# A change to a kernel

A Trainium2 kernel in raw Bass. Each change is traced through the code before it is run; then its result is given, and at the end why.

## The inputs

The reference program's inputs, by name, type and shape:

~~~text
L0_attn_x: float32 [2, 1024, 512]
L0_attn_wq: float32 [512, 512]
L0_attn_wk: float32 [512, 512]
L0_attn_wv: float32 [512, 512]
L0_attn_wo: float32 [512, 512]
L0_ffn_W_base: float32 [512, 512]
L0_ffn_b_base: float32 [512]
L0_ffn_W_router: float32 [8, 512]
L0_ffn_A_stack: float32 [8, 16, 512]
L0_ffn_B_stack: float32 [8, 512, 16]
~~~

## The kernel

This version passes the check below. Parts that the changes do not touch are left out, as marked.

~~~python
from contextlib import ExitStack
import numpy as np
import concourse.bass as bass
from concourse import mybir
F32 = mybir.dt.float32
F32R = mybir.dt.float32r
BF16 = mybir.dt.bfloat16
U32 = mybir.dt.uint32
ACT = mybir.ActivationFunctionType
ALU = mybir.AluOpType
AX = mybir.AxisListType
P = 128
B, S, D = 2, 1024, 512
H, HD = 32, 16
E, R = 8, 16
ER = E * R
KT = D // P
CHUNK = 512
CHUNKS = S // CHUNK
TPC = CHUNK // P
NCH = B * CHUNKS
QH = 4
NG = H // QH
ROUNDS = B * NG
GW = QH * HD
TT = S // P
PARTS = 3
SLOTS = 6
KROWS = SLOTS * HD
MROWS = KROWS + 2
THETA = 10000.0
EPS = 1e-5
SCALE = float(HD) ** -0.5
LORA_SCALE = 32.0 / R
MASKED = -1e30
RING = 3
FLIGHT = 2
PC = 4
TILES = B * TT
WEIGHT_TURNS = KT + 3
STAGED = 16 * (5 + KT)
def max_tasks():
    tasks = []
    for i in [*range(TPC, TT), *range(TPC)]:
        width = (i + 1) * P
        for part, w in enumerate([min(width, CHUNK)] + ([width - CHUNK] if width > CHUNK else [])):
            per = min(QH, CHUNK // w)
            per = 1 if per == 3 else per
            for h in range(0, QH, per):
                tasks.append((i, part, h, per, w))
    return tasks
def preln_block(nc, x, wq, wk, wv, wo, w_base, b_base, w_router, a_stack, b_stack, cos_t, sin_t, consts, out):
    tasks = max_tasks()
    NT = len(tasks)
    units = [(1, j) for j in range(TT)] + [(0, j) for j in range(TPC)]
    NU = len(units)
# ... lines 57 to 61 left out
    LATE = sum(t[0] >= TPC for t in tasks)
    extras, turn_of, given = {}, {}, 0
    for k, piece in enumerate(pieces_of_work):
        upto = NT * sum(spans[:k + 1]) // sum(spans)
        here = []
        for f in range(given, upto):
            here.append(f)
            if f == LATE + 2:
                here.append("M1")
        if piece == (TT + 1, 2):
            here.append("O0")
        given = upto
        extras[piece] = here
    extras["end"] = ["M0", "O1"]
    order = [e for here in extras.values() for e in here]
    turn_of = {e: k for k, e in enumerate(e for e in order if e not in ("O0", "O1"))}
    TURNS = len(turn_of)
    FIRST_TURNS = NT + 2
    BANKS = 3
    assert given == NT and RING % BANKS == 0
    with ExitStack() as ctx:
        def sb(name, shape, dt=F32):
            return ctx.enter_context(nc.sbuf_tensor(name, shape, dt))
        def sem(name):
            return ctx.enter_context(nc.semaphore(name))
# ... lines 87 to 94 left out
        bt_hl = sb("bt_hl", [P, 2, D], F32R)
        bias = sb("bias", [P, D])
        small = sb("small", [P, 280])
        mxp = sb("mxp", [P, QH, TPC, 2])
        nm = sb("nm", [P, CHUNKS, QH, TPC])
        mrow = sb("mrow", [P, CHUNKS, 2, P], BF16)
        rc = sb("rc", [P, CHUNKS, CHUNK // (2 * HD), 1])
        ident = cst[:, 0:P]
        iota = cst[:, 3 * P:3 * P + E]
        KB = 256
        def slicer(tensor):
            return lambda at, n: tensor[:, int(at * KB):int((at + n) * KB)]
        with ExitStack() as stage:
            def own(name, shape, dt=F32):
                return stage.enter_context(nc.sbuf_tensor(name, shape, dt))
# ... lines 110 to 122 left out
        att = sb("att", [P, B * KT, S])
        with ExitStack() as stage:
            region = slicer(stage.enter_context(nc.sbuf_tensor("arena2", [P, 92 * KB], F32)))
        qs = region(0, 24).bitcast(BF16).rearrange("p (s c h n) -> p s c h n", s=RING, c=CHUNKS, h=QH)
        ks = region(24, 24).bitcast(BF16).rearrange("p (s h n) -> p s h n", s=RING, h=QH)
        pr = region(48, 24).rearrange("p (s h n) -> p s h n", s=RING, h=QH)
        vs = region(72, 12).rearrange("p (s j h d) -> p s j h d", s=RING, j=TT, h=QH)
        ot, dn = (region(84 + 4 * k, 4).rearrange("p (c n) -> p c n", c=2) for k in range(2))
        with ExitStack() as stage:
            stage.enter_context(nc.sbuf_tensor("last_slot", [P, 8 * KB], F32))
            at_hl = stage.enter_context(nc.sbuf_tensor("at_hl", [P, FLIGHT, 2, KT, P], F32R))
            xnT_hl = stage.enter_context(nc.sbuf_tensor("xnT_hl", [P, FLIGHT, 2, KT, P], F32R))
            hT_hl = stage.enter_context(nc.sbuf_tensor("hT_hl", [P, FLIGHT, 2, P], F32R))
            region = slicer(stage.enter_context(nc.sbuf_tensor("arena3", [P, 17 * KB], F32)))
        x1, x1b, xn, y3 = (region(4 * k, 4).rearrange("p (u n) -> p u n", u=FLIGHT) for k in range(4))
        h3 = region(16, 1).rearrange("p (u n) -> p u n", u=FLIGHT)
        xr = v_all[:].rearrange("p j (b d) -> p j b d", b=B)
        xrf = v_all[:].rearrange("p j n -> p (j n)")
        ps = ctx.enter_context(nc.psum_tensor("ps", [P, 8, 512], F32))
        pieces = nc.dram_tensor("pieces", [2, PARTS, ROUNDS, QH, HD, S], BF16).ap()
        stats = small[:, 0:24].rearrange("p (t n) -> p t n", t=4)
        mv = small[:, 24:32].rearrange("p (t n) -> p t n", t=4)
        veps = small[:, 32:36]
        rstd = small[:, 36:40]
        mhalf = small[:, 40:44]
        top = small[:, 48:80].rearrange("p (u n) -> p u n", u=4)
# ... lines 149 to 169 left out
        m1_ready, rc_ready = sem("m1_ready"), sem("rc_ready")
# ... lines 171 to 178 left out
        ones_set, vs_ready = sem("ones_set"), sem("vs_ready")
        stack_loaded = [sem(f"stack_loaded{s}") for s in range(RING)]
        rows_loaded = [sem(f"rows_loaded{c}") for c in range(CHUNKS)]
        bank_filled, bank_emptied = sem("bank_filled"), sem("bank_emptied")
        late_reduced, nm_ready = sem("late_reduced"), sem("nm_ready")
        k_scores, exp_done, pv_done = sem("k_scores"), sem("exp_done"), sem("pv_done")
        o_copied, dn_ready, scaled, divided = sem("o_copied"), sem("dn_ready"), sem("scaled"), sem("divided")
        att_stored = [sem(f"att_stored{c}") for c in range(CHUNKS)]
        xr_loaded, tiles_there = sem("xr_loaded"), sem("tiles_there")
        ath_ready, atl_ready, wo_ready = sem("ath_ready"), sem("atl_ready"), sem("wo_ready")
        x1_ready, aggr3, eps3, rstd3, xn3 = (sem(n) for n in ("x1_ready", "aggr3", "eps3", "rstd3", "xn3"))
        xnT_ready, xnh_ready, xnl_ready, ar_ready = (sem(n) for n in ("xnT_ready", "xnh_ready", "xnl_ready", "ar_ready"))
        x1b_ready, gap_ready, ex_ready, h_ready = (sem(n) for n in ("x1b_ready", "gap_ready", "ex_ready", "h_ready"))
        hT_ready, hh_ready, hl_ready = sem("hT_ready"), sem("hh_ready"), sem("hl_ready")
        y_psum, y_read = sem("y_psum"), sem("y_read")
        y_stored = [sem(f"y_stored{u}") for u in range(FLIGHT)]
        TP, QK, VP = (0, 1), (2, 3, 4, 5), (6, 7)
        KS_BANK, RING_BANK, O_BANK = 0, 4, 7
        BASE, WO_BANK, XT_BANK, HT_BANK, AR_BANK = 0, 2, 4, 5, 6
        MAXIMA_DONE = BANKS + FIRST_TURNS + (ROUNDS - 1) * TURNS
        PV_DONE = RING + ROUNDS * NU
        ATT_ROUND = 16 * QH
        def turn(n, e):
            if isinstance(n, int) and n == -1:
                return e if e in range(NT) else NT + ("M1", "M0").index(e)
            return n * TURNS + (FIRST_TURNS + turn_of[e])
        def ring_bank(n, s, e):
            if isinstance(n, int):
                return RING_BANK + turn(n, e) % BANKS
            return RING_BANK + (FIRST_TURNS + s * TURNS + turn_of[e]) % BANKS
        def all_steps(eng, step):
            for t in range(FLIGHT):
                step(t, t)
            with eng.Fori(0, (TILES - 2 * FLIGHT) // FLIGHT) as i:
                for u in range(FLIGHT):
                    step(i * FLIGHT + FLIGHT + u, u)
            for t in range(TILES - FLIGHT, TILES + 2):
                step(t, t % FLIGHT)
        def has(t, ahead):
            return not isinstance(t, int) or 0 <= t + ahead < TILES
        def att_tile(t, u):
            return att[:, u * KT:(u + 1) * KT, bass.ds((t - u) * (P // B), P)]
        def weight_turn(g):
            bank = ps[:, TP[g % 2]]
            if g < KT:
                return wb_hl[:, :, g], bank
            if g == KT:
                return ar_hl[:, :, :, 0:ER], bank.rearrange("p (k n) -> p k n", k=KT)
            if g == KT + 1:
                return ar_hl[:, :, :, ER:ER + E], bank[:, 0:KT * E].rearrange("p (k n) -> p k n", k=KT)
            return bt_hl[:], bank
        def alone(eng):
            eng.sem_inc(carried, 1)
        block = ctx.enter_context(nc.Block())
        xrows = x.rearrange("b (c t p) d -> (b c) p t d", c=CHUNKS, p=P)
        @block.sync
        def _(sp):
            for done in (*stored, *y_stored):
                sp.sem_inc(done, 16)
            for done in att_stored:
                sp.sem_inc(done, ATT_ROUND)
            sp.dma_start(cst[:], consts).then_inc(consts_loaded, 16)
            sp.dma_start(xin, xrows[0]).then_inc(x_loaded, 16)
            for w, src in enumerate((wq, wk, wv)):
                sp.dma_start(w_raw[:, w], src.rearrange("(k p) n -> p k n", p=P)).then_inc(weights_loaded[w], 16)
                if w == 0:
                    sp.dma_start(cs[:, 0], cos_t).then_inc(tables_loaded, 16)
                    sp.dma_start(cs[:, 1], sin_t).then_inc(tables_loaded, 16)
            for k in range(NCH):
                b, c = k // CHUNKS, k % CHUNKS
                for m in range(2 * KT):
# ... lines 250 to 252 left out
                    row = b * NG * GW + (m % KT) * P
                    sp.dma_start(dst[row:row + P, :, c * CHUNK:(c + 1) * CHUNK], pc[:, t % PC]).then_inc(stored[t % PC], 16)
                    if m == 0 and k + 1 < NCH:
                        sp.wait_ge(tp_ready, TPC * (k + 1))
# ... lines 257 to 266 left out
            sp.wait_ge(v_copied, 2 + TPC * NCH)
            def load_round(n, s):
                for qk, dst, use in ((0, qs, (0, 0, 0, 1, 1, 2)), (1, ks, (0, 1, 2, 0, 1, 0))):
                    for slot, part in enumerate(use):
                        src = pieces[qk, part].rearrange("n h d t -> d n h t")[:, bass.ds(n, 1)].rearrange("d n h t -> d (n h) t")
                        if qk == 0:
                            src = src.rearrange("d h (c t) -> d c h t", c=CHUNKS)
                        sp.dma_start(dst[HD * slot:HD * (slot + 1), s], src).then_inc(stack_loaded[s], 16)
            def load_rows(n, s, c):
                sp.wait_ge(bank_emptied, BANKS + turn(n - 1, ("M0", "M1")[c]) + 1)
                for a in range(2):
                    sp.dma_start(qs[KROWS + a:KROWS + a + 1, s, c].rearrange("p h (i t) -> p (h i) t", t=P),
                                 mrow[0:QH * TPC, c, a, :]).then_inc(rows_loaded[c], 16)
            def pack_outputs(n, pair, half, cc):
                sp.wait_ge(divided, 2 * n + cc + 1)
                for h in range(QH):
                    row = half * GW + h * HD
                    dst = att[row:row + HD, bass.ds(pair, 1), cc * CHUNK:(cc + 1) * CHUNK].rearrange("p o n -> p (o n)")
                    sp.dma_start(dst, ot[2 * HD * h:2 * HD * h + HD, cc]).then_inc(att_stored[cc], 16)
            def sp_round(n, u, pair):
                load_rows(n + 1, (u + 1) % RING, 1)
                pack_outputs(n, pair, u % 2, 0)
                load_rows(n + 1, (u + 1) % RING, 0)
                pack_outputs(n, pair, u % 2, 1)
                sp.wait_ge(pv_done, RING + NU * (n + 1))
            for n in range(RING):
                load_round(n, n)
            for c in (1, 0):
                load_rows(0, 0, c)
            PERIOD = 2 * RING
            LOOPED = (ROUNDS - 1 - RING) // PERIOD * PERIOD
            with sp.Fori(0, LOOPED // PERIOD) as i:
                for u in range(PERIOD):
                    n = i * PERIOD + u
                    sp_round(n, u, i * RING + u // 2)
                    load_round(n + RING, u % RING)
            for n in range(LOOPED, ROUNDS - 1):
                sp_round(n, n % PERIOD, n // 2)
                if n + RING < ROUNDS:
                    load_round(n + RING, n % RING)
                if n == ROUNDS - RING:
                    sp.wait_ge(vs_ready, ROUNDS)
                    for b in range(B):
                        for c in range(CHUNKS):
                            rows = x[b, (1 - c) * CHUNK:(2 - c) * CHUNK].rearrange("(j p) d -> p j d", p=P)
                            sp.dma_start(xr[:, c * TPC:(c + 1) * TPC, b], rows).then_inc(xr_loaded, 16)
            for cc in range(CHUNKS):
                pack_outputs(ROUNDS - 1, (ROUNDS - 1) // 2, (ROUNDS - 1) % 2, cc)
                sp.wait_ge(att_stored[cc], ATT_ROUND * (ROUNDS + 1))
                sp.sem_inc(tiles_there, B * TPC)
            for cc in range(CHUNKS):
                with sp.Fori(0, TPC) as i:
                    for b in range(B):
                        sp.wait_ge(y_read, FLIGHT + cc * B * TPC + i * B + b + 1)
                        dst = out[b, (1 - cc) * CHUNK:(2 - cc) * CHUNK].rearrange("(j p) d -> p j d", p=P)[:, bass.ds(i, 1)]
                        sp.dma_start(dst.rearrange("p j d -> p (j d)"), y3[:, b]).then_inc(y_stored[b], 16)
            for done in y_stored:
                sp.wait_ge(done, 16 + 16 * TT)
        @block.gpsimd
        def _(pool):
            nc.gpsimd.memset(mhalf, -0.5).then_inc(half_ready, 1)
            pool.sem_inc(p3_ready, 2)
            pool.wait_ge(half_ready, 1)
            for w in (1, 2):
                pool.wait_ge(wh_ready, w + 1)
                nc.gpsimd.tensor_tensor(w_hl[:, 1, w], w_raw[:, w], w_hl[:, 0, w].bitcast(F32), ALU.subtract).then_inc(
                    wl_ready_pool, 1)
            pool.wait_ge(tables_loaded, 32)
            with pool.Fori(0, B) as b:
                for c in range(CHUNKS):
                    k = b * CHUNKS + c
                    pool.wait_ge(aggr_done, k + 1)
                    alone(pool)
                    nc.gpsimd.tensor_scalar(veps, mv[:, :, 1], EPS, 1.0, ALU.add, ALU.mult).then_inc(eps_added, 1)
                    pool.wait_ge(eps_added, k + 1)
                    nc.gpsimd.tensor_tensor(rstd, veps, mhalf, ALU.pow).then_inc(rstd_ready, 1)
                    for m in range(2 * KT + 2):
                        t = k * 2 * KT + m
                        if m < 2 * KT:
                            pool.wait_ge(qf_ready, t + 1)
                            pool.wait_ge(r1_ready, t + 1)
                            nc.gpsimd.tensor_tensor(ro[:, m % 2], qf[:, m % 2], cs[:, 0, c * CHUNK:(c + 1) * CHUNK],
                                                    ALU.mult).then_inc(t1_ready, 1)
                        if m >= 2:
                            pool.wait_ge(p2_ready, t - 1)
                            v = (m - 2) % PC
                            nc.gpsimd.tensor_tensor(pc[:, v, 2], r1[:, m % 2], pc[:, v, 1], ALU.subtract).then_inc(p3_ready, 1)
            pool.wait_ge(v_copied, 2 + TPC * NCH)
            pool.wait_ge(wt_copied, WEIGHT_TURNS + 1)
            for s in range(PC):
                pool.wait_ge(stored[s], 16 * (1 + NCH * 2 * KT // PC))
            nc.gpsimd.memset(ks[KROWS:MROWS], 1.0).then_inc(ones_set, 1)
            pool.wait_ge(ones_set, 1)
            nc.gpsimd.memset(vs[:, :, :, :, HD:2 * HD], 1.0).then_inc(ones_set, 1)
            def gather_v(n, s):
                src = v_all[:, :, bass.ds(n * GW, GW)].rearrange("p j (h d) -> p j h d", h=QH)
                nc.gpsimd.tensor_copy(vs[:, s, :, :, 0:HD], src).then_inc(vs_ready, 1)
            for n in range(RING):
                gather_v(n, n)
            with pool.Fori(0, (ROUNDS - 1) // RING - 1) as i:
                for u in range(RING):
                    n = i * RING + u
                    pool.wait_ge(pv_done, RING + NU * (n + 1))
                    gather_v(n + RING, u)
            for n in range(ROUNDS - 1 - RING, ROUNDS - 1):
                if n + RING < ROUNDS:
                    pool.wait_ge(pv_done, RING + NU * (n + 1))
                    gather_v(n + RING, n % RING)
            def low_att(t, u):
                pool.wait_ge(ath_ready, t + 1)
                nc.gpsimd.tensor_tensor(at_hl[:, u, 1], att_tile(t, u), at_hl[:, u, 0].bitcast(F32), ALU.subtract).then_inc(
                    atl_ready, 1)
            def pool_step(t, u):
                if has(t, 1):
                    low_att(t + 1, (u + 1) % FLIGHT)
                if has(t, 0):
                    pool.wait_ge(aggr3, t + 1)
                    alone(pool)
                    nc.gpsimd.tensor_scalar(veps[:, u:u + 1], mv[:, u, 1:2], EPS, 1.0, ALU.add, ALU.mult).then_inc(eps3, 1)
                    pool.wait_ge(eps3, t + 1)
                    nc.gpsimd.tensor_tensor(rstd[:, u:u + 1], veps[:, u:u + 1], mhalf[:, 0:1], ALU.pow).then_inc(rstd3, 1)
                    pool.wait_ge(y_read, t + 1)
                    nc.gpsimd.tensor_tensor(x1b[:, u], x1[:, u], bias[:], ALU.add).then_inc(x1b_ready, 1)
            low_att(0, 0)
            pool.sem_inc(x1b_ready, FLIGHT)
            all_steps(pool, pool_step)
        @block.scalar
        def _(act):
            act.sem_inc(v_copied, 2)
            for w in range(3):
                act.wait_ge(weights_loaded[w], 16)
                nc.scalar.copy(w_hl[:, 0, w], w_raw[:, w]).then_inc(wh_ready, 1)
            with act.Fori(0, B) as b:
                for c in range(CHUNKS):
                    k = b * CHUNKS + c
                    for t in range(TPC):
                        act.wait_ge(tp_ready, k * TPC + t + 1)
                        nc.scalar.copy(xT_hl[:, c, 0, :, t * P:(t + 1) * P],
                                       ps[:, TP[t % 2]].rearrange("p (k n) -> p k n", k=KT)).then_inc(xh_ready, 1)
                    for m in range(2 * KT + 2):
                        t = k * 2 * KT + m
                        if m < 2 * KT:
                            act.wait_ge(qk_ready, t + 1)
                            nc.scalar.copy(qf[:, m % 2], ps[:, QK[m % 4]]).then_inc(qf_ready, 1)
                        if 1 <= m <= 2 * KT:
                            v = (m - 1) % PC
                            act.wait_ge(ro_ready, t)
                            act.wait_ge(stored[v], 16 + 16 * (k * (2 * KT // PC) + (m - 1) // PC))
                            nc.scalar.copy(pc[:, v, 0], ro[:, (m - 1) % 2]).then_inc(p1_ready, 1)
                        if m >= 2:
                            act.wait_ge(r1_ready, t + 1)
                            nc.scalar.copy(pc[:, (m - 2) % PC, 1], r1[:, m % 2]).then_inc(p2_ready, 1)
                    for t in range(TPC):
                        act.wait_ge(v_ready, k * TPC + t + 1)
                        nc.scalar.copy(v_all[:, c * TPC + t, bass.ds(b * D, D)], ps[:, VP[t % 2]]).then_inc(v_copied, 1)
            act.wait_ge(staged, STAGED)
            nc.scalar.copy(wo_hl[:, 0], wo_st).then_inc(wth_ready, 1)
            for g in range(WEIGHT_TURNS):
                act.wait_ge(wt_ready, g + 1)
                dst, src = weight_turn(g)
                nc.scalar.copy(dst[:, 0], src).then_inc(wth_ready, 1)
            def exps(n, u, slot):
                c, j = units[u]
                w = CHUNK - max(0, j - c * TPC) * P
                for hp in range(2):
                    act.wait_ge(k_scores, 2 * NU * n + 2 * u + hp + 1)
                    if hp == 0:
                        act.wait_ge(pv_done, NU * n + u + 1)
                    nc.scalar.activation(pr[:, slot, 2 * hp:2 * hp + 2, 0:w], ps[:, KS_BANK + 2 * hp:KS_BANK + 2 * hp + 2, 0:w],
                                         ACT.Exp, scale=SCALE).then_inc(exp_done, 1)
            def copy_output(n, cc, done):
                act.wait_ge(pv_done, RING + NU * n + done)
                act.wait_ge(att_stored[cc], ATT_ROUND * (n + 1))
                nc.scalar.copy(ot[:, cc], ps[:, O_BANK]).then_inc(o_copied, 1)
            def act_round(n):
                for u in range(NU):
                    exps(n, u, u % RING)
                    if u == TT:
                        copy_output(n, 0, TT)
                if isinstance(n, int) and n == ROUNDS - 1:
                    high_att(0, 0)
                copy_output(n, 1, NU)
            def high_att(t, u):
                act.wait_ge(tiles_there, t + 1)
                nc.scalar.copy(at_hl[:, u, 0], att_tile(t, u)).then_inc(ath_ready, 1)
            act.sem_inc(exp_done, 2)
            act.sem_inc(o_copied, 1)
# ... lines 454 to 457 left out
            def act_step(t, u):
                w = (u + 1) % FLIGHT
                if has(t, 1):
                    if not (isinstance(t, int) and t == 0):
                        act.wait_ge(wo_ready, t)
                    high_att(t + 1, w)
                if has(t, -2):
                    act.wait_ge(hT_ready, t - 1)
                    nc.scalar.copy(hT_hl[:, u, 0], ps[:, HT_BANK, 0:P]).then_inc(hh_ready, 1)
                if has(t, -1):
                    act.wait_ge(gap_ready, t)
                    nc.scalar.activation(ex[:, w:w + 1], gap[:, w:w + 1], ACT.Exp).then_inc(ex_ready, 1)
                if has(t, 0):
                    act.wait_ge(xnT_ready, t + 1)
                    nc.scalar.copy(xnT_hl[:, u, 0], ps[:, XT_BANK].rearrange("p (k n) -> p k n", k=KT)).then_inc(xnh_ready, 1)
            all_steps(act, act_step)
        @block.vector
        def _(dve):
            steps = [0]
            def link(ins, base):
                steps[0] += 1
                ins.then_inc(dve_step, 1)
                dve.wait_ge(dve_step, base + steps[0])
# ... lines 481 to 490 left out
            with dve.Fori(0, B) as b:
                for c in range(CHUNKS):
# ... lines 493 to 496 left out
                    for t in range(TPC):
                        dve.wait_ge(stats_done, k * TPC + t + 1)
                        alone(dve)
                        last = nc.vector.bn_aggr(mv[:, t], stats[:, t])
                    last.then_inc(aggr_done, 1)
                    dve.wait_ge(rstd_ready, k + 1)
                    for t in range(TPC):
# ... lines 504 to 531 left out
            for g in range(WEIGHT_TURNS):
                dve.wait_ge(wth_ready, g + 2)
                dst, src = weight_turn(g)
                nc.vector.tensor_tensor(dst[:, 1], src, dst[:, 0].bitcast(F32), ALU.subtract).then_inc(wt_copied, 1)
            dve.sem_inc(bank_emptied, BANKS)
            def maximum(n, s, e):
                i, part, h, per, w = tasks[e]
                dve.wait_ge(bank_filled, turn(n, e) + 1)
                src = ps[:, ring_bank(n, s, e), 0:per * w].rearrange("p (h n) -> p h n", h=per)
                if i < TPC:
                    nc.vector.tensor_reduce(nm[:, 0, h:h + per, i], src, AX.X, ALU.max, negate=True).then_inc(bank_emptied, 1)
                else:
                    nc.vector.tensor_reduce(mxp[:, h:h + per, i - TPC, part], src, AX.X, ALU.max).then_inc(bank_emptied, 1)
                    if e == LATE - 1:
                        dve.wait_ge(bank_emptied, BANKS + turn(n, e) + 1)
                        nc.vector.tensor_reduce(nm[:, 1], mxp[:], AX.X, ALU.max, negate=True).then_inc(nm_ready, 1)
            def split_rows(n, s, e, m):
                c = ("M0", "M1").index(e)
                dve.wait_ge(bank_filled, turn(n, e) + 1)
                if not (isinstance(m, int) and m == 0):
                    dve.wait_ge(rows_loaded[c], m * 32)
                rows = ps[0:QH * TPC, ring_bank(n, s, e), 0:P]
                nc.vector.tensor_copy(mrow[0:QH * TPC, c, 0], rows).then_inc(m1_ready, 1)
                dve.wait_ge(m1_ready, 2 * m + 2 - c)
                nc.vector.tensor_tensor(mrow[0:QH * TPC, c, 1], rows, mrow[0:QH * TPC, c, 0], ALU.subtract).then_inc(
                    bank_emptied, 1)
            def normalise(n, cc):
                dve.wait_ge(o_copied, 2 * n + cc + 2)
                alone(dve)
                nc.vector.transpose(dn[:, cc], ot[:, cc]).then_inc(dn_ready, 1)
                dve.wait_ge(dn_ready, 2 * n + cc + 1)
                blocks = dn[:, cc].rearrange("p (g r) -> p g r", r=2 * HD)
                nc.vector.reciprocal(rc[:, cc], blocks[:, :, HD:HD + 1]).then_inc(rc_ready, 1)
                dve.wait_ge(rc_ready, 2 * n + cc + 1)
                nc.vector.tensor_tensor(blocks[:, :, 0:HD], blocks[:, :, 0:HD], rc[:, cc].broadcast_to([P, CHUNK // (2 * HD), HD]),
                                        ALU.mult).then_inc(scaled, 1)
                dve.wait_ge(scaled, 2 * n + cc + 1)
                nc.vector.transpose(ot[:, cc], dn[:, cc]).then_inc(divided, 1)
            for e in [*range(NT), "M1", "M0"]:
                split_rows(-1, -1, e, 0) if e in ("M1", "M0") else maximum(-1, -1, e)
            with dve.Fori(0, (ROUNDS - 1) // RING) as i:
                for u in range(RING):
                    n = i * RING + u
                    for e in order:
                        if e in ("M1", "M0"):
                            split_rows(n, u, e, n + 1)
                        elif e in ("O0", "O1"):
                            normalise(n, ("O0", "O1").index(e))
                        else:
                            maximum(n, u, e)
            dve.sem_inc(x1_ready, FLIGHT)
            dve.sem_inc(h_ready, FLIGHT)
            dve.sem_inc(y_read, FLIGHT)
            for cc in range(CHUNKS):
                normalise(ROUNDS - 1, cc)
            dve.wait_ge(xr_loaded, 16 * B * CHUNKS)
            dve.wait_ge(staged, STAGED)
            def moments(t, u, base):
                dve.wait_ge(x1b_ready, t + 1)
                dve.wait_ge(wo_ready, t + 1)
                nc.vector.tensor_tensor(x1[:, u], ps[:, WO_BANK + u], residual(t), ALU.add).then_inc(x1_ready, 1)
                dve.wait_ge(x1_ready, FLIGHT + t + 1)
                link(nc.vector.bn_stats(stats[:, u], x1[:, u]), base)
                alone(dve)
                nc.vector.bn_aggr(mv[:, u], stats[:, u]).then_inc(aggr3, 1)
            def residual(t):
                return xrf[:, t * D:(t + 1) * D] if isinstance(t, int) else xrf[:, bass.ds(t * D, D)]
            def top_two(t, u, base):
                dve.wait_ge(ar_ready, t + 1)
                link(nc.vector.tensor_copy(lg[:, u], ps[:, AR_BANK + u, ER:ER + E]), base)
                alone(dve)
                link(nc.vector.max(top[:, u], lg[:, u]), base)
                nc.vector.tensor_tensor(gap[:, u:u + 1], top[:, u, 1:2], top[:, u, 0:1], ALU.subtract).then_inc(gap_ready, 1)
                link(nc.vector.max_index(topi[:, u], top[:, u], lg[:, u]), base)
                link(nc.vector.tensor_copy(idxf[:, u], topi[:, u, 0:2]), base)
            def weigh(t, u, base):
                dve.wait_ge(ex_ready, t + 1)
                link(nc.vector.tensor_scalar(den[:, u:u + 1], ex[:, u:u + 1], 1.0, 1.0 / LORA_SCALE, ALU.add, ALU.mult), base)
                link(nc.vector.reciprocal(w0[:, u:u + 1], den[:, u:u + 1]), base)
                link(nc.vector.tensor_tensor(w1[:, u:u + 1], w0[:, u:u + 1], ex[:, u:u + 1], ALU.mult), base)
                link(nc.vector.tensor_scalar(comb0[:, u], iota, idxf[:, u, 0:1], w0[:, u:u + 1], ALU.is_equal, ALU.mult), base)
                link(nc.vector.tensor_scalar(comb1[:, u], iota, idxf[:, u, 1:2], w1[:, u:u + 1], ALU.is_equal, ALU.mult), base)
                link(nc.vector.tensor_tensor(comb[:, u], comb0[:, u], comb1[:, u], ALU.add), base)
                nc.vector.tensor_tensor(h3[:, u].rearrange("p (e r) -> p e r", e=E),
                                        ps[:, AR_BANK + u, 0:ER].rearrange("p (e r) -> p e r", e=E),
                                        comb[:, u].unsqueeze(2).broadcast_to([P, E, R]), ALU.mult).then_inc(h_ready, 1)
            LINKS = (1, 3 + 1, 6)
# ... lines 619 to 646 left out
            def stored_before(t, u):
                return (t - u) * (16 // FLIGHT)
            all_steps(dve, dve_step_of)
        @block.tensor
        def _(pe):
            mm, tr = nc.tensor.matmul, nc.tensor.transpose
            pe.wait_ge(consts_loaded, 16)
            def three_products(out_ap, stationary, moving, first, last_of_group):
                for p, (a, b) in enumerate(((0, 0), (0, 1), (1, 0))):
                    done = mm(out_ap, stationary(a), moving(b), start=first and p == 0, stop=last_of_group and p == 2)
                return done
# ... lines 658 to 706 left out
            def extra(n, s, e):
                bank = ring_bank(n, s, e)
                pe.wait_ge(bank_emptied, turn(n, e) + 1)
                if e in ("M1", "M0"):
                    c = ("M0", "M1").index(e)
                    if c == 1:
                        pe.wait_ge(nm_ready, n + 2)
                    else:
                        pe.wait_ge(bank_emptied, BANKS + turn(n, NT - 1) + 1)
                    last = tr(ps[0:QH * TPC, bank, 0:P], nm[:, c].rearrange("p h i -> p (h i)"), ident)
                else:
                    i, part, h0, per, w = tasks[e]
                    v = (s + 1) % RING
                    diagonal = part * CHUNK + w == (i + 1) * P
                    for h in range(per):
                        o = ps[:, bank, h * w:(h + 1) * w]
                        last = mm(o, qs[0:KROWS, v, i // TPC, h0 + h, i % TPC * P:(i % TPC + 1) * P],
                                  ks[0:KROWS, v, h0 + h, part * CHUNK:part * CHUNK + w], start=True, stop=not diagonal)
                        if diagonal:
                            last = mm(o[:, w - P:w], ident_b[:], mask_q[:], start=False, stop=True)
                last.then_inc(bank_filled, 1)
            def times_v(n, s, u):
                c, j = units[u]
                q0 = max(0, j - c * TPC) * P
                pe.wait_ge(exp_done, 2 + 2 * NU * n + 2 * u + 2)
                if u == 0:
                    pe.wait_ge(vs_ready, n + 1)
                if j == 0:
                    pe.wait_ge(o_copied, 2 * n + (u > 0) + 1)
                for h in range(QH):
                    last = mm(ps[2 * HD * h:2 * HD * (h + 1), O_BANK, q0:CHUNK], vs[:, s, j, h], pr[:, u % RING, h, 0:CHUNK - q0],
                              start=j == 0, stop=j == last_of[c])
                last.then_inc(pv_done, 1)
            def key_scores(n, s, u, hp):
                c, j = units[u]
                q0 = CHUNK - width[u]
                pe.wait_ge(exp_done, 2 * NU * n + 2 * u + hp + 1)
                for h in (2 * hp, 2 * hp + 1):
                    diagonal = j >= c * TPC
                    o = ps[:, KS_BANK + h]
                    last = mm(o[:, 0:width[u]], ks[0:MROWS, s, h, j * P:(j + 1) * P], qs[0:MROWS, s, c, h, q0:CHUNK],
                              start=True, stop=not diagonal)
                    if diagonal:
                        last = mm(o[:, 0:P], ident_b[:], mask_k[:], start=False, stop=True)
                last.then_inc(k_scores, 1)
            def first_scores(n, s):
                pe.wait_ge(rows_loaded[1], 32 * n + 32)
                for hp in range(2):
                    key_scores(n, s, 0, hp)
            def pe_round(n, s, following=True):
# ... lines 757 to 759 left out
                for u in range(1, NU):
                    if u == TT:
                        pe.wait_ge(rows_loaded[0], 32 * n + 32)
                    for k in range(3):
                        if k < 2:
                            key_scores(n, s, u, k)
                        else:
                            times_v(n, s, u - 1)
                        for e in extras[u, k]:
                            if following and e != "O0":
                                extra(n, s, e)
                times_v(n, s, NU - 1)
                if following:
                    first_scores(n + 1, (s + 1) % RING)
                    extra(n, s, "M0")
            pe.sem_inc(pv_done, RING)
# ... lines 776 to 785 left out
            def pe_step(t, u):
                w = (u + 1) % FLIGHT
                if isinstance(t, int) and t == 1:
                    pe.wait_ge(o_copied, 1 + 2 * ROUNDS)
                if has(t, 0):
                    pe.wait_ge(atl_ready, t + 1)
                    pe.wait_ge(x1_ready, t + 1)
                    for kt in range(KT):
                        last = three_products(ps[:, WO_BANK + u], lambda a: at_hl[:, u, a, kt], lambda a: wo_hl[:, a, kt],
                                              kt == 0, kt == KT - 1)
                    last.then_inc(wo_ready, 1)
                if has(t, -2):
                    pe.wait_ge(h_ready, FLIGHT + t - 1)
# ... lines 799 to 819 left out
_INS = ['L0_attn_x', 'L0_attn_wq', 'L0_attn_wk', 'L0_attn_wv', 'L0_attn_wo', 'L0_ffn_W_base', 'L0_ffn_b_base',
# ... lines 821 to 824 left out
    pair = (np.arange(P) % HD) // 2
# ... lines 826 to 830 left out
    row, col = np.arange(P)[:, None], np.arange(P)[None, :]
# ... lines 832 to 835 left out
def kernel(**inputs):
    import concourse.bacc as bacc
    from concourse.bass_utils import run_bass_kernel_spmd
    nc = bacc.Bacc("TRN2", target_bir_lowering=False, num_devices=1)
    arrays = {f"in_{name}": np.ascontiguousarray(inputs[name]) for name in _INS}
    arrays.update(_shape_constants())
    args = [nc.dram_tensor(n, a.shape, mybir.dt.from_np(a.dtype), kind="ExternalInput").ap() for n, a in arrays.items()]
    args.append(nc.dram_tensor("out", (B, S, D), F32, kind="ExternalOutput").ap())
    preln_block(nc, *args)
    r = run_bass_kernel_spmd(nc, [arrays], core_ids=[0])
    return r.results[0]["out"]
~~~

## The check

Each version is built for the chip and then run in the instruction-level simulator with its race detector on. The run must end, and the outputs must be finite and agree with the reference within bounds. A version can fail by a data race, a semaphore race, a deadlock, NaN or inf, wrong values, a read of memory that it has not written, or a refusal by the build. The simulator fills memory that was never written with NaN and refuses most reads of bytes that still belong to an earlier tile. The race detector takes semaphore waits and drains, with what follows from them, as order. Queue order serves between TensorE's matmuls and transposes, except in the row-tile case below; on another engine it does not order a compute instruction's write after an earlier compute instruction's read, whatever the distance. It also counts as data races, when nothing orders them, two engines on one PSUM bank and 32-partition quadrant, reads included; two matmuls from different row tiles of one tiling mode into one bank and quadrant; and two Pool instructions in which different Q7 cores both read or both write the same 16 partitions, the cores being counted from each operand's start partition. A wait on an engine's compute instruction covers its earlier compute instructions. Most reads of SBUF or PSUM bytes last written under another tensor's name are refused, padding included.

## Change 1, to the kernel above

~~~diff
--- before.py
+++ after.py
@@ -68,13 +68,13 @@
             here.append(f)
             if f == LATE + 2:
                 here.append("M1")
-        if piece == (TT + 1, 2):
-            here.append("O0")
+        if piece == (3, 2):
+            here.append("R")
         given = upto
         extras[piece] = here
-    extras["end"] = ["M0", "O1"]
+    extras["end"] = ["M0"]
     order = [e for here in extras.values() for e in here]
-    turn_of = {e: k for k, e in enumerate(e for e in order if e not in ("O0", "O1"))}
+    turn_of = {e: k for k, e in enumerate(e for e in order if e != "R")}
     TURNS = len(turn_of)
     FIRST_TURNS = NT + 2
     BANKS = 3
@@ -98,7 +98,7 @@
         mxp = sb("mxp", [P, QH, TPC, 2])
         nm = sb("nm", [P, CHUNKS, QH, TPC])
         mrow = sb("mrow", [P, CHUNKS, 2, P], BF16)
-        rc = sb("rc", [P, CHUNKS, CHUNK // (2 * HD), 1])
+        rc = sb("rc", [P, CHUNKS * QH * CHUNK // P])
         ident = cst[:, 0:P]
         iota = cst[:, 3 * P:3 * P + E]
         KB = 256
@@ -127,7 +127,8 @@
         ks = region(24, 24).bitcast(BF16).rearrange("p (s h n) -> p s h n", s=RING, h=QH)
         pr = region(48, 24).rearrange("p (s h n) -> p s h n", s=RING, h=QH)
         vs = region(72, 12).rearrange("p (s j h d) -> p s j h d", s=RING, j=TT, h=QH)
-        ot, dn = (region(84 + 4 * k, 4).rearrange("p (c n) -> p c n", c=2) for k in range(2))
+        ot = region(84, 4).rearrange("p (c n) -> p c n", c=2)
+        rcb = region(88, 4)
         with ExitStack() as stage:
             stage.enter_context(nc.sbuf_tensor("last_slot", [P, 8 * KB], F32))
             at_hl = stage.enter_context(nc.sbuf_tensor("at_hl", [P, FLIGHT, 2, KT, P], F32R))
@@ -139,6 +140,8 @@
         xr = v_all[:].rearrange("p j (b d) -> p j b d", b=B)
         xrf = v_all[:].rearrange("p j n -> p (j n)")
         ps = ctx.enter_context(nc.psum_tensor("ps", [P, 8, 512], F32))
+        outs = nc.dram_tensor("outs", [ROUNDS, QH, 2 * HD, S], F32).ap()
+        recs = nc.dram_tensor("recs", [ROUNDS, QH, S], F32).ap()
         pieces = nc.dram_tensor("pieces", [2, PARTS, ROUNDS, QH, HD, S], BF16).ap()
         stats = small[:, 0:24].rearrange("p (t n) -> p t n", t=4)
         mv = small[:, 24:32].rearrange("p (t n) -> p t n", t=4)
@@ -182,8 +185,9 @@
         bank_filled, bank_emptied = sem("bank_filled"), sem("bank_emptied")
         late_reduced, nm_ready = sem("late_reduced"), sem("nm_ready")
         k_scores, exp_done, pv_done = sem("k_scores"), sem("exp_done"), sem("pv_done")
-        o_copied, dn_ready, scaled, divided = sem("o_copied"), sem("dn_ready"), sem("scaled"), sem("divided")
-        att_stored = [sem(f"att_stored{c}") for c in range(CHUNKS)]
+        o_copied, ot_stored = sem("o_copied"), [sem(f"ot_stored{c}") for c in range(CHUNKS)]
+        dens_loaded, rec_ready, rec_stored = sem("dens_loaded"), sem("rec_ready"), sem("rec_stored")
+        att_loaded, rcb_loaded, divided = sem("att_loaded"), sem("rcb_loaded"), sem("divided")
         xr_loaded, tiles_there = sem("xr_loaded"), sem("tiles_there")
         ath_ready, atl_ready, wo_ready = sem("ath_ready"), sem("atl_ready"), sem("wo_ready")
         x1_ready, aggr3, eps3, rstd3, xn3 = (sem(n) for n in ("x1_ready", "aggr3", "eps3", "rstd3", "xn3"))
@@ -197,7 +201,8 @@
         BASE, WO_BANK, XT_BANK, HT_BANK, AR_BANK = 0, 2, 4, 5, 6
         MAXIMA_DONE = BANKS + FIRST_TURNS + (ROUNDS - 1) * TURNS
         PV_DONE = RING + ROUNDS * NU
-        ATT_ROUND = 16 * QH
+        PERIOD = 2 * RING
+        LOOPED = (ROUNDS - 1 - RING) // PERIOD * PERIOD
         def turn(n, e):
             if isinstance(n, int) and n == -1:
                 return e if e in range(NT) else NT + ("M1", "M0").index(e)
@@ -206,9 +211,11 @@
             if isinstance(n, int):
                 return RING_BANK + turn(n, e) % BANKS
             return RING_BANK + (FIRST_TURNS + s * TURNS + turn_of[e]) % BANKS
-        def all_steps(eng, step):
+        def all_steps(eng, step, between=None):
             for t in range(FLIGHT):
                 step(t, t)
+            if between:
+                between()
             with eng.Fori(0, (TILES - 2 * FLIGHT) // FLIGHT) as i:
                 for u in range(FLIGHT):
                     step(i * FLIGHT + FLIGHT + u, u)
@@ -235,8 +242,8 @@
         def _(sp):
             for done in (*stored, *y_stored):
                 sp.sem_inc(done, 16)
-            for done in att_stored:
-                sp.sem_inc(done, ATT_ROUND)
+            for done in ot_stored:
+                sp.sem_inc(done, 16)
             sp.dma_start(cst[:], consts).then_inc(consts_loaded, 16)
             sp.dma_start(xin, xrows[0]).then_inc(x_loaded, 16)
             for w, src in enumerate((wq, wk, wv)):
@@ -277,33 +284,48 @@
                 for a in range(2):
                     sp.dma_start(qs[KROWS + a:KROWS + a + 1, s, c].rearrange("p h (i t) -> p (h i) t", t=P),
                                  mrow[0:QH * TPC, c, a, :]).then_inc(rows_loaded[c], 16)
-            def pack_outputs(n, pair, half, cc):
-                sp.wait_ge(divided, 2 * n + cc + 1)
-                for h in range(QH):
-                    row = half * GW + h * HD
-                    dst = att[row:row + HD, bass.ds(pair, 1), cc * CHUNK:(cc + 1) * CHUNK].rearrange("p o n -> p (o n)")
-                    sp.dma_start(dst, ot[2 * HD * h:2 * HD * h + HD, cc]).then_inc(att_stored[cc], 16)
-            def sp_round(n, u, pair):
+            def store_outputs(n, cc):
+                sp.wait_ge(o_copied, 2 * n + cc + 2)
+                dst = outs[bass.ds(n, 1), :, :, cc * CHUNK:(cc + 1) * CHUNK].rearrange("n h r q -> (n h r) q")
+                sp.dma_start(dst, ot[:, cc]).then_inc(ot_stored[cc], 16)
+            def load_outputs(k, n, pair, half, c0, c1):
+                for cc in range(c0, c1):
+                    sp.wait_ge(ot_stored[cc], 16 * (n + 2))
+                src = outs[bass.ds(n, 1), :, :, c0 * CHUNK:c1 * CHUNK]
+                dst = att[half * GW:(half + 1) * GW, bass.ds(pair, 1), c0 * CHUNK:c1 * CHUNK].rearrange("p o n -> p (o n)")
+                sp.dma_start(dst, src[:, :, 0:HD].rearrange("n h d q -> (n h) d q")).then_inc(att_loaded, 16)
+                sp.wait_ge(rec_ready, k + 1)
+                rows = (c1 - c0) * P // CHUNKS
+                sp.dma_start(rc[0:rows], src[:, :, HD].rearrange("n h (x w) -> (n h) x w", x=rows // QH)).then_inc(
+                    dens_loaded, 16)
+            def spread_reciprocals(k, n, half, c0, c1):
+                rows = (c1 - c0) * P // CHUNKS
+                flat = recs[bass.ds(n, 1), :, c0 * CHUNK:c1 * CHUNK].rearrange("n h q -> (n h) q")
+                sp.wait_ge(rec_ready, k + 2)
+                sp.dma_start(flat.rearrange("h (x w) -> h x w", x=rows // QH), rc[0:rows]).then_inc(rec_stored, 16)
+                sp.wait_ge(rec_stored, 16 * (k + 1))
+                sp.wait_ge(divided, k + 1)
+                src = flat.unsqueeze(1).broadcast_to([QH, HD, (c1 - c0) * CHUNK])
+                sp.dma_start(rcb[half * GW:(half + 1) * GW, c0 * CHUNK:c1 * CHUNK], src).then_inc(rcb_loaded, 16)
+            def sp_round(n, u, pair, load=True):
                 load_rows(n + 1, (u + 1) % RING, 1)
-                pack_outputs(n, pair, u % 2, 0)
+                store_outputs(n, 0)
                 load_rows(n + 1, (u + 1) % RING, 0)
-                pack_outputs(n, pair, u % 2, 1)
-                sp.wait_ge(pv_done, RING + NU * (n + 1))
+                store_outputs(n, 1)
+                load_outputs(n, n, pair, u % 2, 0, CHUNKS)
+                if load:
+                    sp.wait_ge(pv_done, RING + NU * (n + 1))
+                    load_round(n + RING, u % RING)
+                spread_reciprocals(n, n, u % 2, 0, CHUNKS)
             for n in range(RING):
                 load_round(n, n)
             for c in (1, 0):
                 load_rows(0, 0, c)
-            PERIOD = 2 * RING
-            LOOPED = (ROUNDS - 1 - RING) // PERIOD * PERIOD
             with sp.Fori(0, LOOPED // PERIOD) as i:
                 for u in range(PERIOD):
-                    n = i * PERIOD + u
-                    sp_round(n, u, i * RING + u // 2)
-                    load_round(n + RING, u % RING)
+                    sp_round(i * PERIOD + u, u, i * RING + u // 2)
             for n in range(LOOPED, ROUNDS - 1):
-                sp_round(n, n % PERIOD, n // 2)
-                if n + RING < ROUNDS:
-                    load_round(n + RING, n % RING)
+                sp_round(n, n % PERIOD, n // 2, n + RING < ROUNDS)
                 if n == ROUNDS - RING:
                     sp.wait_ge(vs_ready, ROUNDS)
                     for b in range(B):
@@ -311,9 +333,10 @@
                             rows = x[b, (1 - c) * CHUNK:(2 - c) * CHUNK].rearrange("(j p) d -> p j d", p=P)
                             sp.dma_start(xr[:, c * TPC:(c + 1) * TPC, b], rows).then_inc(xr_loaded, 16)
             for cc in range(CHUNKS):
-                pack_outputs(ROUNDS - 1, (ROUNDS - 1) // 2, (ROUNDS - 1) % 2, cc)
-                sp.wait_ge(att_stored[cc], ATT_ROUND * (ROUNDS + 1))
-                sp.sem_inc(tiles_there, B * TPC)
+                last = (ROUNDS - 1) % 2
+                store_outputs(ROUNDS - 1, cc)
+                load_outputs(ROUNDS - 1 + cc, ROUNDS - 1, (ROUNDS - 1) // 2, last, cc, cc + 1)
+                spread_reciprocals(ROUNDS - 1 + cc, ROUNDS - 1, last, cc, cc + 1)
             for cc in range(CHUNKS):
                 with sp.Fori(0, TPC) as i:
                     for b in range(B):
@@ -326,6 +349,8 @@
         def _(pool):
             nc.gpsimd.memset(mhalf, -0.5).then_inc(half_ready, 1)
             pool.sem_inc(p3_ready, 2)
+            nc.gpsimd.memset(rc[:], 1.0).then_inc(dens_loaded, 16)
+            pool.sem_inc(divided, 2)
             pool.wait_ge(half_ready, 1)
             for w in (1, 2):
                 pool.wait_ge(wh_ready, w + 1)
@@ -361,17 +386,30 @@
             def gather_v(n, s):
                 src = v_all[:, :, bass.ds(n * GW, GW)].rearrange("p j (h d) -> p j h d", h=QH)
                 nc.gpsimd.tensor_copy(vs[:, s, :, :, 0:HD], src).then_inc(vs_ready, 1)
+            def divide(k, n, pair, half, c0, c1):
+                pool.wait_ge(att_loaded, 16 * (k + 1))
+                pool.wait_ge(rcb_loaded, 16 * (k + 1))
+                cols = slice(c0 * CHUNK, c1 * CHUNK)
+                rows = slice(half * GW, (half + 1) * GW)
+                a = att[rows, bass.ds(pair, 1), cols].rearrange("p o n -> p (o n)")
+                nc.gpsimd.tensor_tensor(a, a, rcb[rows, cols], ALU.mult).then_inc(divided, 1)
+            def pool_round(n, u, pair, gather=True):
+                if gather:
+                    pool.wait_ge(pv_done, RING + NU * (n + 1))
+                    gather_v(n + RING, u % RING)
+                divide(n, n, pair, u % 2, 0, CHUNKS)
             for n in range(RING):
                 gather_v(n, n)
-            with pool.Fori(0, (ROUNDS - 1) // RING - 1) as i:
-                for u in range(RING):
-                    n = i * RING + u
-                    pool.wait_ge(pv_done, RING + NU * (n + 1))
-                    gather_v(n + RING, u)
-            for n in range(ROUNDS - 1 - RING, ROUNDS - 1):
-                if n + RING < ROUNDS:
-                    pool.wait_ge(pv_done, RING + NU * (n + 1))
-                    gather_v(n + RING, n % RING)
+            with pool.Fori(0, LOOPED // PERIOD) as i:
+                for u in range(PERIOD):
+                    pool_round(i * PERIOD + u, u, i * RING + u // 2)
+            for n in range(LOOPED, ROUNDS - 1):
+                pool_round(n, n % PERIOD, n // 2, n + RING < ROUNDS)
+            def divide_last(cc):
+                k = ROUNDS - 1 + cc
+                divide(k, ROUNDS - 1, (ROUNDS - 1) // 2, (ROUNDS - 1) % 2, cc, cc + 1)
+                pool.wait_ge(divided, 2 + k + 1)
+                pool.sem_inc(tiles_there, B * TPC)
             def low_att(t, u):
                 pool.wait_ge(ath_ready, t + 1)
                 nc.gpsimd.tensor_tensor(at_hl[:, u, 1], att_tile(t, u), at_hl[:, u, 0].bitcast(F32), ALU.subtract).then_inc(
@@ -387,9 +425,10 @@
                     nc.gpsimd.tensor_tensor(rstd[:, u:u + 1], veps[:, u:u + 1], mhalf[:, 0:1], ALU.pow).then_inc(rstd3, 1)
                     pool.wait_ge(y_read, t + 1)
                     nc.gpsimd.tensor_tensor(x1b[:, u], x1[:, u], bias[:], ALU.add).then_inc(x1b_ready, 1)
+            divide_last(0)
             low_att(0, 0)
             pool.sem_inc(x1b_ready, FLIGHT)
-            all_steps(pool, pool_step)
+            all_steps(pool, pool_step, lambda: divide_last(1))
         @block.scalar
         def _(act):
             act.sem_inc(v_copied, 2)
@@ -436,15 +475,13 @@
                                          ACT.Exp, scale=SCALE).then_inc(exp_done, 1)
             def copy_output(n, cc, done):
                 act.wait_ge(pv_done, RING + NU * n + done)
-                act.wait_ge(att_stored[cc], ATT_ROUND * (n + 1))
+                act.wait_ge(ot_stored[cc], 16 * (n + 1))
                 nc.scalar.copy(ot[:, cc], ps[:, O_BANK]).then_inc(o_copied, 1)
             def act_round(n):
                 for u in range(NU):
                     exps(n, u, u % RING)
                     if u == TT:
                         copy_output(n, 0, TT)
-                if isinstance(n, int) and n == ROUNDS - 1:
-                    high_att(0, 0)
                 copy_output(n, 1, NU)
             def high_att(t, u):
                 act.wait_ge(tiles_there, t + 1)
@@ -470,6 +507,7 @@
                 if has(t, 0):
                     act.wait_ge(xnT_ready, t + 1)
                     nc.scalar.copy(xnT_hl[:, u, 0], ps[:, XT_BANK].rearrange("p (k n) -> p k n", k=KT)).then_inc(xnh_ready, 1)
+            high_att(0, 0)
             all_steps(act, act_step)
         @block.vector
         def _(dve):
@@ -555,18 +593,10 @@
                 dve.wait_ge(m1_ready, 2 * m + 2 - c)
                 nc.vector.tensor_tensor(mrow[0:QH * TPC, c, 1], rows, mrow[0:QH * TPC, c, 0], ALU.subtract).then_inc(
                     bank_emptied, 1)
-            def normalise(n, cc):
-                dve.wait_ge(o_copied, 2 * n + cc + 2)
+            def reciprocals(k, rows=P):
+                dve.wait_ge(dens_loaded, 16 * (k + 2))
                 alone(dve)
-                nc.vector.transpose(dn[:, cc], ot[:, cc]).then_inc(dn_ready, 1)
-                dve.wait_ge(dn_ready, 2 * n + cc + 1)
-                blocks = dn[:, cc].rearrange("p (g r) -> p g r", r=2 * HD)
-                nc.vector.reciprocal(rc[:, cc], blocks[:, :, HD:HD + 1]).then_inc(rc_ready, 1)
-                dve.wait_ge(rc_ready, 2 * n + cc + 1)
-                nc.vector.tensor_tensor(blocks[:, :, 0:HD], blocks[:, :, 0:HD], rc[:, cc].broadcast_to([P, CHUNK // (2 * HD), HD]),
-                                        ALU.mult).then_inc(scaled, 1)
-                dve.wait_ge(scaled, 2 * n + cc + 1)
-                nc.vector.transpose(ot[:, cc], dn[:, cc]).then_inc(divided, 1)
+                nc.vector.reciprocal(rc[0:rows], rc[0:rows]).then_inc(rec_ready, 1)
             for e in [*range(NT), "M1", "M0"]:
                 split_rows(-1, -1, e, 0) if e in ("M1", "M0") else maximum(-1, -1, e)
             with dve.Fori(0, (ROUNDS - 1) // RING) as i:
@@ -575,15 +605,16 @@
                     for e in order:
                         if e in ("M1", "M0"):
                             split_rows(n, u, e, n + 1)
-                        elif e in ("O0", "O1"):
-                            normalise(n, ("O0", "O1").index(e))
+                        elif e == "R":
+                            reciprocals(n - 1)
                         else:
                             maximum(n, u, e)
             dve.sem_inc(x1_ready, FLIGHT)
             dve.sem_inc(h_ready, FLIGHT)
             dve.sem_inc(y_read, FLIGHT)
+            reciprocals(ROUNDS - 2)
             for cc in range(CHUNKS):
-                normalise(ROUNDS - 1, cc)
+                reciprocals(ROUNDS - 1 + cc, P // CHUNKS)
             dve.wait_ge(xr_loaded, 16 * B * CHUNKS)
             dve.wait_ge(staged, STAGED)
             def moments(t, u, base):
@@ -766,7 +797,7 @@
                         else:
                             times_v(n, s, u - 1)
                         for e in extras[u, k]:
-                            if following and e != "O0":
+                            if following and e != "R":
                                 extra(n, s, e)
                 times_v(n, s, NU - 1)
                 if following:
~~~

### Trace

**1. Hunks in order.**
- `extras`/`order`/`turn_of`: "O0" and "O1" go, and "R" enters at piece (3, 2) with no turn.
- `rc` becomes [128, 32]. `dn` becomes `rcb` = region(88, 4), 1024 floats per partition. DRAM tensors `outs` and `recs` are added.
- Semaphores: `att_stored`, `dn_ready` and `scaled` go. `ot_stored[2]`, `dens_loaded`, `rec_ready`, `rec_stored`, `att_loaded` and `rcb_loaded` come, and `divided` changes hands.
- `PERIOD` and `LOOPED` move up, and `all_steps` gains `between`.
- SP: `pack_outputs` becomes `store_outputs`, `load_outputs` and `spread_reciprocals`.
- Pool: a memset of `rc`, `divided` += 2, `divide` per round, `divide_last`, and `tiles_there` now comes from Pool.
- ACT: `copy_output` waits `ot_stored`, and `high_att(0, 0)` moves after the rounds.
- DVE: `normalise` becomes `reciprocals`. PE skips "R".

**2. Turns.** ROUNDS = 16, NU = 12, PERIOD = 6, LOOPED = (15-3)//6*6 = 12. "R" has no PE work, is left out of `turn_of`, and does not touch `bank_emptied`, so bank numbering is undisturbed. `pieces_of_work` is left out, but its keys have the form (u, k), as `extras[u, k]` shows.

**3. Output store.** `o_copied` starts at 1, so copy (n, cc) brings it to 2n+cc+2, which is the value SP waits for. ACT's next copy waits `ot_stored[cc]` at 16(n+1). With the initial 16, that means store n-1 is complete. `outs[n, :, :, cc]` merges to 128 rows of 512, matching `ot[:, cc]`. The loads wait 16(n+2), so store n has landed. DRAM read-after-write is closed.

**4. The `rc` cycle.** `reciprocals(k)` waits `dens_loaded` at 16(k+2). For k=-1 that is the memset's 16. For k=0 it is 32, after the first load. It leaves `rec_ready` at k+2. Load k waits `rec_ready` at k+1, meaning reciprocal k-1 is finished, and SP has already waited `rec_stored` at 16k, so the store of k-1 has finished reading. At the end k=14, 15 and 16 give waits 256, 272 and 288 against loads 0..16 plus the memset, which agrees. Shapes: full rounds use 128 rows as 4 x 32 x 32, and half rounds use 64 rows as 4 x 16 x 32. The DMA pairs a [128, 32] side with a [4, 32, 32] side of equal element count. Kept code already pairs [1, 16, 128] with [16, 128]. The Trainium skill does not say how the builder compares shapes.

**5. Deadlock?** DVE stops at "R" of round n for the dens load of n-1. SP issues that after `o_copied` for (n-1, 1), which needs PE only to the end of round n-1. SP then waits `rec_ready` n+1, which comes from "R" in round n. Before that point PE needs rows for n (loaded earlier in SP round n-1) and the stack for n+1 (SP round n-2). Pool's `gather_v(n+3)` precedes `divide(n)`, so PE round n+1 is not starved: its gather was in pool round n-2. On DVE the tail runs reciprocals 14, 15, 16; on Pool it runs `divide_last(0)`, `tiles_there` 8, and tiles 0..7 over columns 0..511. `divide_last(1)` comes after two steps. The printed part of the chain closes.

**6. Use of `rcb`.** `divided` starts at 2 and `divide(k)` leaves 3+k. `spread(k)` waits k+1, so `divide(k-2)`, the last reader of the same half, is finished. For k=15 and 16 the half is 1 and the last full reader is `divide(13)`, giving 16. The waits are 16 and 17. Overwriting `rcb` is ordered.

**7. Can `att_loaded` be met by the wrong DMA?** Pool waits 16(k+1). SP issues the att load k+1 after `spread(k)`, which proves only `divide(k-2)`. Nothing on SP waits for att load k. Its increments and those of k+1 could both be outstanding when Pool waits for k. The same holds for `rcb_loaded`: rcb load k+1 follows `divided` >= k+2, proving `divide(k-1)`. DMA completion is not FIFO per issuing engine in the Trainium skill's "DMA: Bandwidth & Descriptors", which warns that two in-flight DMAs on one semaphore can satisfy a wait early. This stands as a real weakness of class C, depending on how the detector treats two DMAs of one SP queue.

**8. Pool neighbours: which cores touch which partitions?** `divide` takes `rows = slice(half * GW, (half + 1) * GW)`. For odd n this is 64..127. Counted from the operand's start partition, core 0 works 64..79, core 1 works 80..95, core 2 works 96..111 and core 3 works 112..127. `gather_v` covers all 128 partitions from start 0, so there core 4 works 64..79 and core 7 works 112..127. Both instructions read and write SBUF. For even n, start 0 gives the same cores and no conflict.

**9. Is there a wait between them at n=1?** Pool order in round 1 is: wait `pv_done` 27, `gather_v(4, 1)` incrementing `vs_ready`, wait `att_loaded` 32, wait `rcb_loaded` 32, `divide(1)` on 64..127. Does a wait carry completion of `gather_v(4)`? `vs_ready` 5 is first waited by PE in round 4. `rcb_loaded` for k=1 comes from SP after `rec_ready` 3, which is DVE's "R" in round 2, and after `divided` >= 2, which is the initial increment. PE in round 2 has waited only `vs_ready` 3. None of these reaches gather 4. So core 4 in the gather and core 0 in the divide both write partitions 64..79 with nothing ordering them. Pool program order does not hold one core against another.

**10. The other side.** `divide(1)` raises `divided` to 4. Pool's next instruction is `gather_v(5)` after `pv_done` 39. SP waits `divided` 4 only in `spread(3)`, so this pair is unordered too. The pattern repeats at n=3, 5 and onwards. The kept code shows the care needed: `memset(ks[KROWS:MROWS])` starts at partition 96, and `pool.wait_ge(ones_set, 1)` stands before the next memset although that writes another tensor. No such wait surrounds `divide`.

**11. Remaining places.** `divide_last(0)` also runs at start 64, and Pool waits `divided` 18 after it, so `low_att` is clear of it. `high_att(0, 0)` comes later than before, so the `at_hl` bytes over old `qs` slots 1 and 2 are free. Without `normalise`, `mxp` is ordered through `nm_ready`, PE and `bank_filled`, and `mrow` through `rows_loaded`. Neither relied on the removed `o_copied` waits. Space: `rcb` replaces `dn` in place and `rc` keeps its 32 floats.

**12. Weighing.** Values, counts and progress appear right. Two ordering faults remain. The Pool core conflict between `gather_v(n + RING)` and `divide(n)` for odd n is present on every schedule, since no wait joins them, and it falls directly under the data-race rule. The shared `att_loaded` and `rcb_loaded` semaphores are the second candidate and could be reported instead. The forecast is a data race reported at the first odd-half `divide`.

Verdict before the run: it fails with a data race (chance of passing: 12 in 100).

### Result

The version failed with a semaphore race.

~~~text
SemaphoreRace: SP (I-347) increments semaphore 162:att_loaded from 16 to 32 and is not ordered after Pool (I-1155)'s wait for it >= 16, which can be met by SP (I-244) (incremented it to 16) and also by this update: on hardware the wait may pass after either.
~~~

## Trying a fix

Step 7: I-347 is the next SP load raising `att_loaded` to 32, I-244 the one raising it to 16 for Pool's I-1155. `rcb_loaded` needs the same landing wait on SP. Steps 8 to 10 require Pool waits around odd `divide`, also before `divide_last(1)`.

~~~diff
--- before.py
+++ after.py
@@ -302,4 +302,5 @@
                 rows = (c1 - c0) * P // CHUNKS
                 flat = recs[bass.ds(n, 1), :, c0 * CHUNK:c1 * CHUNK].rearrange("n h q -> (n h) q")
+                sp.wait_ge(att_loaded, 16 * (k + 1))
                 sp.wait_ge(rec_ready, k + 2)
                 sp.dma_start(flat.rearrange("h (x w) -> h x w", x=rows // QH), rc[0:rows]).then_inc(rec_stored, 16)
@@ -308,4 +309,5 @@
                 src = flat.unsqueeze(1).broadcast_to([QH, HD, (c1 - c0) * CHUNK])
                 sp.dma_start(rcb[half * GW:(half + 1) * GW, c0 * CHUNK:c1 * CHUNK], src).then_inc(rcb_loaded, 16)
+                sp.wait_ge(rcb_loaded, 16 * (k + 1))
             def sp_round(n, u, pair, load=True):
                 load_rows(n + 1, (u + 1) % RING, 1)
@@ -394,8 +396,10 @@
                 a = att[rows, bass.ds(pair, 1), cols].rearrange("p o n -> p (o n)")
                 nc.gpsimd.tensor_tensor(a, a, rcb[rows, cols], ALU.mult).then_inc(divided, 1)
+                pool.wait_ge(divided, k + 3)
             def pool_round(n, u, pair, gather=True):
                 if gather:
                     pool.wait_ge(pv_done, RING + NU * (n + 1))
                     gather_v(n + RING, u % RING)
+                    pool.wait_ge(vs_ready, n + RING + 1)
                 divide(n, n, pair, u % 2, 0, CHUNKS)
             for n in range(RING):
@@ -408,6 +412,7 @@
             def divide_last(cc):
                 k = ROUNDS - 1 + cc
+                if cc == 1:
+                    pool.wait_ge(x1b_ready, 2 * FLIGHT)
                 divide(k, ROUNDS - 1, (ROUNDS - 1) // 2, (ROUNDS - 1) % 2, cc, cc + 1)
-                pool.wait_ge(divided, 2 + k + 1)
                 pool.sem_inc(tiles_there, B * TPC)
             def low_att(t, u):
~~~

Load k has landed before SP issues load k+1, so each later increment follows those that Pool's wait counted. Pool now waits for `vs_ready` n+4, `divided` k+3 and `x1b_ready` 4, each raised by its own earlier instructions, so no cycle arises. The counts fit all 17 divides. The remaining risk is an ordering that the removed `normalise` supplied at a left-out or printed place, hidden so far by the first message. Chance of passing: 77 in 100.

The patched version passed the check.

The pass confirms that the ordering set is enough under the check; the patched version was not run on a chip. The patch cures the fault with more order than needed: `pool_round` waits in even rounds too, of which only round 12 needs a wait, because its `gather_v(15)` is the last gather before `divide(13)` and round 13 has none of its own. SP waits for `rcb_loaded` at once, though that wait could stand just before the next load on that semaphore. The Pool waits were not tested alone. Steps 8 to 10 do not reach `divide_last(1)`; that place follows from the code.

## Why change 1 failed

An increment that a wait for at least a count did not count is safe when ordered after the wait, or after the increments that the wait counted. The change left the loads with neither order. Before it, `act.wait_ge(att_stored[cc], ATT_ROUND * (n + 1))` preceded the copy, and `divided` let SP issue the next stores only after that copy.

A chip is likely not exposed. The Trainium skill's "DMA: Bandwidth & Descriptors" says that a later DMA's early engine completions can fill an earlier one's count. Here SP issues load k+1 only after the load of `rc` that follows load k has landed, so that likely cannot happen (not run).

The trace in hindsight. Step 7 had the right counts. The errors are its hedge, "depending on how the detector treats two DMAs of one SP queue", and the ranking in step 12. The check lists a semaphore race as a failure of its own, beside the data race.

The order was also readable. `divide(1)`, the first odd half, waits `att_loaded` at `16 * (k + 1)` = 32. Only the unordered increment from 16 to 32 can supply that, so the semaphore race precedes the core conflict of steps 8 to 10. Step 8 itself had cleared even n.

That core conflict is a real hazard by the code, though no run shows it by itself. The patched version orders it with `pool.wait_ge(vs_ready, n + RING + 1)` and `pool.wait_ge(divided, k + 3)`.

Step 11 missed a similar place. `divide_last(1)` starts at partition 64 after the full-width `x1b` add of tile 1, with no printed wait on that add between them. The patched version adds `pool.wait_ge(x1b_ready, 2 * FLIGHT)`. Step 11 also has a small slip without effect on the result: by the printed shapes `at_hl` takes 8 KiB per partition, so it covers old `qs` slot 1 only, and `xnT_hl` covers slot 2.

To carry over. When successive DMAs of a loop share one semaphore, check that a DMA which a wait does not count is issued only after those that the wait counts have landed or after the consumer has passed that wait, subtracting any initial increments from the count that is meant to prove it. When two faults are found, see whether reaching one requires the very increment that commits the other.
